# A change to a kernel

A Trainium2 kernel in raw Bass. Each change is traced through the code before it is run; then its result is given, and at the end why.

## The kernel

This version passes the check below. Parts that the changes do not touch are left out, as marked.

~~~python
from contextlib import ExitStack
import concourse.bass as bass
from concourse import mybir
fp32 = mybir.dt.float32
int32 = mybir.dt.int32
bf16 = mybir.dt.bfloat16
fp32r = mybir.dt.float32r
ALU = mybir.AluOpType
ACT = mybir.ActivationFunctionType
NP = 128
B, F, K = 2048, 26, 32
H = 128
ND = 16
N1, N2 = 512, 256
TILES = B // NP
Q = NP // K
GROUPS = NP // Q
HALF = GROUPS // 2
UNIT = 2
UNITS = GROUPS // UNIT
BANK = 512
HF = F // 2
def tri(r):
    return r * (r + 1) // 2
NPAIR = tri(HF)
CONST = NPAIR
FIELD0 = 96
ROWS = FIELD0 + HF
ONE = F
TS = F + 1
LOW = 64
UPPER = CONST + 1 - LOW
SMALL = 7
TALL = 10
P28, N28 = 0, HF - 1
NU_LAST, MU_SMALL, MU_TALL = 0, 1, 1 + SMALL
P1, N1S = P28 + N28, 4
CROSS = [(0, 4), (4, 7), (7, 10), (10, 13)]
ONE_UPPER = [(1, 3), (2, 3)]
NPACK = P1 + N1S
KP = 96 + UPPER
V_ONE, V_P1 = 0, 1
V_OTHER = V_P1 + N1S
V_OWN = V_OTHER + HF
V_P28 = V_OWN + HF - SMALL
NV = V_P28 + N28
PARTS = 3
SHORTS = 3
def short_fields(rows):
    return sorted(sorted(range(F), key=lambda f: rows[f])[:SHORTS])
def build(nc, dense_ctx, ids, short_ids, tables, W_top1, b_top1, W_top2, b_top2, W_top3, W1, b1, W2, b2, out):
    ctx = ExitStack()
    with ctx:
        def sb(name, shape, dt=fp32):
            return ctx.enter_context(nc.sbuf_tensor(name, shape, dt))
        def sem(name):
            return ctx.enter_context(nc.semaphore(name))
        SHORT = short_fields([table.shape[0] for table in tables])
        SHORT_ROWS = tables[SHORT[0]].shape[0]
        assert all(tables[f].shape[0] == SHORT_ROWS for f in SHORT)
        CHUNK = max(n for n in range(1, NP + 1) if SHORT_ROWS % n == 0)
        CHUNKS = SHORT_ROWS // CHUNK
        idx = [sb(f"idx{n}", [NP, F], int32) for n in range(2)]
        emb = [sb(f"emb{n}", [NP, F * K]) for n in range(2)]
        embT = [sb(f"embT{n}", [NP, F * GROUPS]) for n in range(2)]
        diag = sb("diag", [NP, GROUPS, Q, F + 1])
        PAIRS_SIZE, PACK_SIZE = 2 * HALF * 2 * ROWS, 2 * NPACK * NP
        work = sb("work", [NP, PAIRS_SIZE + PACK_SIZE])
        pairs = work[:, 0:PAIRS_SIZE].rearrange("p (n g c x) -> p n g c x", n=2, g=HALF, c=2)
        packs = work[:, PAIRS_SIZE:PAIRS_SIZE + PACK_SIZE].rearrange("p (n s b) -> p n s b", n=2, s=NPACK)
        t_area = sb("t_area", [NP, 2 * 2 * TS * NP])
        tsum = t_area[:, :].rearrange("p (n s b) -> p n s b", n=2, s=2 * TS)
        v = sb("v", [NP, NV, H])
        ident = sb("ident", [NP, NP])
        top1_hi, top1_lo = (sb(f"top1_{part}", [NP, 2, N1], fp32r) for part in ("hi", "lo"))
        top1d = sb("top1d", [3 * K, N1 + N2], fp32r)
        top2_hi, top2_lo = (sb(f"top2_{part}", [NP, N1 // NP, N2], fp32r) for part in ("hi", "lo"))
        top3 = sb("top3", [NP, N2])
        b2k = sb("b2k", [NP, 1])
        denseT = sb("denseT", [3 * K, B], fp32r)
        z_hi, z_lo = (sb(f"z_{part}", [NP, 2, 2, NP], fp32r) for part in ("hi", "lo"))
        h1_hi, h1_lo = (sb(f"h1_{part}", [NP, 2, N1], fp32r) for part in ("hi", "lo"))
        y = sb("y", [NP, TILES])
        yT = sb("yT", [TILES, NP])[:, :]
        zero = sb("zero", [NP, 1])
        table_parts = sb("table_parts", [CHUNK, SHORTS, CHUNKS, PARTS, K], bf16)
        ids_all = sb("ids_all", [CHUNK, SHORTS, NP], int32)
        ids_left = sb("ids_left", [CHUNK, SHORTS, NP], bf16)
        onehot = sb("onehot", [CHUNK, CHUNKS, SHORTS, NP], bf16)
        first_row_int, first_row = sb("first_row_int", [NP, 1], int32), sb("first_row", [NP, 1])
        moved = work[:, 0:F * F * HF].rearrange("p (c x y z) -> p c x y z", c=2, x=HF, y=F)
        assert F * F * HF <= PAIRS_SIZE + PACK_SIZE
        T_SIZE = 2 * TS * NP
        cut = [0, 0]
        def part_of_tsum(n, size):
            cut[n] += size
            assert cut[n] <= T_SIZE
            return t_area[:, n * T_SIZE + cut[n] - size:n * T_SIZE + cut[n]]
        w2raw = part_of_tsum(0, H * F).rearrange("p (i m) -> p i m", m=F)
        w1raw = part_of_tsum(0, F * F).rearrange("p (r c) -> p r c", c=F)
        w2T = part_of_tsum(1, F * H).rearrange("p (m h) -> p m h", h=H)
        w1p = part_of_tsum(1, 2 * (NPAIR + 1)).rearrange("p (c x) -> p c x", c=2)
        w1s = [part_of_tsum(1, F * HF).rearrange("p (y z) -> p y z", y=F) for c in range(2)]
        top1_raw = part_of_tsum(0, 2 * N1).rearrange("p (a n) -> p a n", a=2)
        extra0 = sb("extra0", [NP, F, NPAIR])
        raw_tables, raw_left = (part_of_tsum(0, SHORTS * CHUNKS * K)[0:CHUNK, :].rearrange("p (j c k) -> p j c k", j=SHORTS, c=CHUNKS)
                                for n in range(2))
        extra = [extra0[:, :, :], part_of_tsum(1, F * NPAIR).rearrange("p (y x) -> p y x", y=F)]
        dense, dense_hi, dense_lo = (v[:, s:s + TILES * K // H, :].rearrange("p s (t c) -> p (s t) c", c=K)
                                     for s in (0, 4, 8))
        top_raw = v[0:3 * K, 12:12 + (N1 + N2) // H, :].rearrange("p s h -> p (s h)")
        assert 12 + (N1 + N2) // H <= V_OWN
        assert F * F * HF <= PAIRS_SIZE + PACK_SIZE // 2
        top2_raw = packs[:, 1, 0:8, :].rearrange("p (a s) b -> p a (s b)", a=N1 // NP)
        dense_hiT, dense_loT = (packs[:, 1, s:s + TILES * K // NP, :].rearrange("p s (t c) -> p (s t) c", c=K)
                                for s in (8, 12))
        psum = ctx.enter_context(nc.psum_tensor("psum", [NP, 8, BANK], fp32))
        T_BANKS = 3
        z_ps, h2_ps, rows_ps = (psum[:, n, :] for n in (3, 6, 7))
        yT_ps = rows_ps
        h1_ps = psum[:, 4:6, :].rearrange("p c (a n b) -> p (c a) n b", n=2, b=NP)
        w1_in, w2_in, b1_in, b2_in = sem("w1_in"), sem("w2_in"), sem("b1_in"), sem("b2_in")
        dense_in, top_in = sem("dense_in"), sem("top_in")
        idx_in = [sem(f"idx_in{n}") for n in range(2)]
        gathered = [[sem(f"gathered{n}_{c}") for c in range(2)] for n in range(2)]
        short_in = sem("short_in")
        ids_in = sem("ids_in")
        rows_known = sem("rows_known")
        left_ready = sem("left_ready")
        onehot_ready = sem("onehot_ready")
        rows_full, rows_ready = sem("rows_full"), sem("rows_ready")
        ident_zero, ident_ready = sem("ident_zero"), sem("ident_ready")
        zero_ready, diag_zero = sem("zero_ready"), sem("diag_zero")
        v_zero, packs_zero = sem("v_zero"), sem("packs_zero")
        dense_pad = sem("dense_pad")
        dense_ready = sem("dense_ready")
        dve_own = sem("dve_own")
        sym_ready = sem("sym_ready")
        prep_full = sem("prep_full")
        prep_out = sem("prep_out")
        extra_ready = sem("extra_ready")
        consts_ready = sem("consts_ready")
        embT_ready, diag_ready = sem("embT_ready"), sem("diag_ready")
        pairs_ready = sem("pairs_ready")
        pieces_out, packs_ready = sem("pieces_out"), sem("packs_ready")
        t_full, t_out = sem("t_full"), sem("t_out")
        z_full, z_out = sem("z_full"), sem("z_out")
        h1_full, h1_out = sem("h1_full"), sem("h1_out")
        top1_in, top1_ready = sem("top1_in"), sem("top1_ready")
        top2_in, top2_ready = sem("top2_in"), sem("top2_ready")
        z_lo_ready, h1_lo_ready = sem("z_lo_ready"), sem("h1_lo_ready")
        h2_full, y_ready = sem("h2_full"), sem("y_ready")
        yT_full, yT_ready = sem("yT_full"), sem("yT_ready")
        stored = sem("stored")
        def rows_in(i, n, c):
            short = sum(f // HF == c for f in SHORT)
            return 16 * (HF - short) * (i + 1) + (16 * short if n == 0 else 0)
        w2T_jobs = [range(m, min(m + 4, F)) for m in range(0, F, 4)]
        v_jobs = [([("one", c, 0, CONST + 1 - c) for c in range(2)],
# ... lines 160 to 164 left out
        for c in range(2):
            for lo in range(0, HF, 4):
                hi = min(lo + 4, HF)
                at = (32 * 2 * c, V_P28 + lo) if lo < N28 else (32 * (2 * c + 1), V_P28 + NU_LAST)
                v_jobs.append(([("other", c, nu, CONST + 1) for nu in range(lo, hi)],
                               [(0, hi - lo, 0, LOW, LOW * c, V_OTHER + lo), (0, hi - lo, LOW, CONST + 1, *at)]))
            for lo in range(0, HF, 4):
                moves = []
                for mu in range(lo, min(lo + 4, HF)):
                    rows = tri(mu + 1)
                    if mu < SMALL:
                        moves.append((mu - lo, 1, 0, rows, 32 * (2 * c + 1), V_P28 + MU_SMALL + mu))
                        continue
                    moves.append((mu - lo, 1, 0, min(rows, LOW), LOW * c, V_OWN + mu - SMALL))
                    if mu >= TALL:
                        moves.append((mu - lo, 1, LOW, rows, 32 * (2 * c + 1), V_P28 + MU_TALL + mu - TALL))
                v_jobs.append(([("own", c, mu, tri(mu + 1)) for mu in range(lo, min(lo + 4, HF))], moves))
        AFTER_W2T = len(w2T_jobs)
        AFTER_MOVED = AFTER_W2T + F
        AFTER_V0 = AFTER_MOVED + (JOBS_W1 + len(v_jobs)) // 2
        PREPS = AFTER_MOVED + len(v_jobs)
        def prep_bank(n):
            return psum[:, 4 + n % 4, :]
        block = ctx.enter_context(nc.Block())
        @block.sync
        def _(eng):
            def load_idx(t, n):
                eng.dma_start(idx[n][:, :], ids[bass.ts(t, NP), :]).then_inc(idx_in[n], 16)
            def load_ids_all(t):
                src = short_ids[:, bass.ts(t, NP)].rearrange("(o j) b -> o j b", o=1)
                eng.dma_start(ids_all[:, :, :], src.broadcast_to([CHUNK, SHORTS, NP])).then_inc(ids_in, 16)
            load_idx(0, 0)
            load_idx(1, 1)
            eng.dma_start(w1raw.rearrange("p r c -> p (r c)"), W1.rearrange("h r c -> h (r c)")).then_inc(w1_in, 16)
            eng.dma_start(w2raw.rearrange("p i m -> p (i m)"), W2.rearrange("h i m -> h (i m)")).then_inc(w2_in, 16)
            for j in range(SHORTS):
                eng.dma_start(raw_tables[:, j].rearrange("p c k -> p (c k)"),
                              tables[SHORT[j]].rearrange("(p c) k -> p (c k)", c=CHUNKS)).then_inc(short_in, 16)
            load_ids_all(1)
            for c in range(2):
                eng.dma_start(w1p[:, c, NPAIR:NPAIR + 1], b1.rearrange("(h o) -> h o", o=1)).then_inc(b1_in, 16)
            eng.dma_start(b2k[:, :], b2.rearrange("(h o) -> h o", o=1)).then_inc(b2_in, 16)
            eng.wait_ge(dense_pad, 1)
            eng.dma_start(dense[:, :, 0:ND], dense_ctx.rearrange("(t p) c -> p t c", p=NP)).then_inc(dense_in, 16)
            eng.dma_start(top1_raw, W_top1[0:2 * H, :].rearrange("(a p) n -> p a n", p=NP)).then_inc(top1_in, 16)
            for at in (0, K, 2 * K):
                eng.dma_start(top_raw[at:at + ND, 0:N1], W_top1[2 * H:2 * H + ND, :]).then_inc(top_in, 16)
                eng.dma_start(top_raw[at + ND:at + ND + 1, N1:N1 + N2], b_top2.rearrange("(o n) -> o n", o=1)).then_inc(top_in, 16)
                eng.dma_start(top_raw[at + ND:at + ND + 1, 0:N1], b_top1.rearrange("(o n) -> o n", o=1)).then_inc(top_in, 16)
            eng.dma_start(top3[:, :], W_top3.rearrange("n o -> o n").broadcast_to([NP, N2])).then_inc(top_in, 16)
            eng.dma_start(top2_raw, W_top2.rearrange("(a p) n -> p a n", p=NP)).then_inc(top2_in, 16)
            def next_ids(i, n):
                t = 2 * i + n
                eng.wait_ge(embT_ready, 2 * t - 2)
                load_idx(t, n)
                load_ids_all(t)
            with eng.Fori(1, TILES // 2) as i:
                for n in range(2):
                    next_ids(i, n)
            eng.wait_ge(yT_ready, 1)
            eng.dma_start(out.rearrange("(t p) o -> t (p o)", p=NP), yT).then_inc(stored, 16)
            eng.wait_ge(stored, 16)
        LOADS_TOP = 10
        @block.gpsimd
        def _(eng):
            eng.memset(ident[:, :], 0.0).then_inc(ident_zero, 1)
            eng.wait_ge(ident_zero, 1)
            eng.affine_select(out=ident[:, :], in_=ident[:, :], compare_op=ALU.not_equal, fill=1.0, base=0,
                              pattern=[[-1, NP]], channel_multiplier=1).then_inc(ident_ready, 1)
            eng.iota(first_row_int[:, :], pattern=[[0, 1]], base=0, channel_multiplier=CHUNKS).then_inc(rows_known, 1)
            def gather(i, n):
                eng.wait_ge(idx_in[n], 16 * i + 16)
                eng.nop(nofuse=True)
                for f in range(F):
                    if f in SHORT and not (isinstance(i, int) and 2 * i + n == 0):
                        continue
                    eng.indirect_dma_start(
                        emb[n][:, f * K:(f + 1) * K], None, tables[f],
                        bass.IndirectOffsetOnAxis(ap=idx[n][:, f:f + 1], axis=0),
                    ).then_inc(gathered[n][f // HF], 16)
            gather(0, 0)
            gather(0, 1)
            with eng.Fori(1, TILES // 2) as i:
                for n in range(2):
                    eng.wait_ge(embT_ready, 2 * (2 * i + n - 1))
                    gather(i, n)
        @block.vector
        def _(eng):
            own = 0
            nc.vector.memset(zero[:, :], 0.0).then_inc(zero_ready, 1)
            nc.vector.memset(top_raw[:, :], 0.0)
            nc.vector.memset(dense, 1.0).then_inc(dense_pad, 1)
            eng.wait_ge(w1_in, 16)
            diagonal = w1raw.rearrange("p r c -> p (r c)")[:, 0:F * F:F + 1]
            nc.vector.tensor_scalar(diagonal, diagonal, 0.5, None, ALU.mult).then_inc(dve_own, 1)
            own += 1
            eng.wait_ge(dve_own, own)
            w1t = w1raw.rearrange("p r c -> p c r")
            for c in range(2):
                mine = slice(HF * c, HF * c + HF)
                for o in range(2):
                    rows = slice(HF * (c ^ o), HF * (c ^ o) + HF)
                    nc.vector.tensor_tensor(w1s[c][:, HF * o:HF * o + HF, :], w1raw[:, rows, mine],
                                            w1t[:, rows, mine], ALU.add)
                for r in range(HF):
                    rows, cols = HF * c + r, slice(HF * c, HF * c + r + 1)
                    last = nc.vector.tensor_tensor(w1p[:, c, tri(r):tri(r) + r + 1], w1raw[:, rows, cols],
                                                   w1t[:, rows, cols], ALU.add)
            last.then_inc(sym_ready, 1)
            eng.wait_ge(diag_zero, 1)
            for q in range(Q):
                part = slice(K * q, K * q + K)
                nc.vector.memset(diag[part, :, q, ONE], 1.0)
            eng.wait_ge(dense_in, 16)
            nc.vector.tensor_copy(dense_hi.bitcast(fp32r), dense).then_inc(dve_own, 1)
            own += 1
            eng.wait_ge(dve_own, own)
            nc.vector.tensor_tensor(dense_lo, dense, dense_hi, ALU.subtract)
            nc.vector.transpose(dense_hiT.rearrange("p t c -> p (t c)"), dense_hi.rearrange("p t c -> p (t c)"))\
                .then_inc(dve_own, 1)
            own += 1
            eng.wait_ge(dve_own, own)
            nc.vector.transpose(dense_loT.rearrange("p t c -> p (t c)"), dense_lo.rearrange("p t c -> p (t c)"))\
                .then_inc(dve_own, 1)
            own += 1
            eng.wait_ge(dve_own, own)
            eng.wait_ge(top_in, 16 * LOADS_TOP)
            nc.vector.tensor_copy(top1d[:, :], top_raw[:, :]).then_inc(dve_own, 1)
            own += 1
            eng.wait_ge(dve_own, own)
            nc.vector.tensor_tensor(top1d[K:2 * K, :], top_raw[K:2 * K, :], top1d[K:2 * K, :].bitcast(fp32), ALU.subtract)
            nc.vector.memset(v[:, V_P1:V_P1 + N1S, :], 0.0)
            eng.wait_ge(b2_in, 16)
            nc.vector.tensor_scalar(b2k[:, :], b2k[:, :], float(K), None, ALU.mult).then_inc(consts_ready, 1)
            def make_onehot(t):
                eng.wait_ge(ids_in, 16 * t)
                nc.vector.tensor_scalar(ids_left[:, :, :], ids_all[:, :, :], first_row[0:CHUNK, 0:1], None,
                                        ALU.subtract).then_inc(left_ready, 1)
                eng.wait_ge(left_ready, t)
                for c in range(CHUNKS):
                    last = nc.vector.tensor_scalar(onehot[:, c], ids_left[:, :, :], float(c), None, ALU.is_equal)
                last.then_inc(onehot_ready, 1)
            def make_rows(t, n):
                eng.wait_ge(rows_full, t)
                for j, f in enumerate(SHORT):
                    last = nc.vector.tensor_reduce(
                        emb[n][:, f * K:f * K + K],
                        rows_ps[:, j * PARTS * K:(j + 1) * PARTS * K].rearrange("p (a k) -> p k a", a=PARTS),
                        mybir.AxisListType.X, ALU.add)
                last.then_inc(rows_ready, 1)
            eng.wait_ge(rows_known, 1)
            nc.vector.tensor_copy(first_row[:, :], first_row_int[:, :])
            eng.wait_ge(short_in, 16 * SHORTS)
            rest = raw_tables
            for part in range(PARTS):
                nc.vector.tensor_copy(table_parts[:, :, :, part, :], rest).then_inc(dve_own, 1)
                own += 1
                eng.wait_ge(dve_own, own)
                if part + 1 < PARTS:
                    nc.vector.tensor_tensor(raw_left, rest, table_parts[:, :, :, part, :], ALU.subtract).then_inc(dve_own, 1)
                    own += 1
                    eng.wait_ge(dve_own, own)
                    rest = raw_left
            for c in range(2):
                eng.wait_ge(prep_out, AFTER_W2T + HF * (c + 1))
                for x in range(HF):
                    halves = moved[:, c, x, x:F, x]
                    last = nc.vector.tensor_scalar(halves, halves, 0.5, None, ALU.mult)
                last.then_inc(dve_own, 1)
                own += 1
                eng.wait_ge(dve_own, own)
                by_x = moved[:, c].rearrange("p x y z -> p y z x")
                for r in range(HF):
# ... lines 338 to 348 left out
            def split_top1():
                eng.wait_ge(top1_in, 16)
                nc.vector.tensor_copy(top1_hi[:, :, :], top1_raw).then_inc(dve_own, 1)
                eng.wait_ge(dve_own, own_top1)
                nc.vector.tensor_tensor(top1_lo[:, :, :], top1_raw, top1_hi[:, :, :].bitcast(fp32), ALU.subtract)\
                    .then_inc(top1_ready, 1)
            def split_top2():
                eng.wait_ge(top2_in, 16)
                nc.vector.tensor_copy(top2_hi[:, :, :], top2_raw).then_inc(dve_own, 1)
                eng.wait_ge(dve_own, own_top2)
                nc.vector.tensor_tensor(top2_lo[:, :, :], top2_raw, top2_hi[:, :, :].bitcast(fp32), ALU.subtract)\
                    .then_inc(top2_ready, 1)
            def zero_packs():
                nc.vector.memset(packs[:, 0, :, :], 0.0).then_inc(dve_own, 1)
                eng.wait_ge(dve_own, own_zeros)
            def lay_out_dense(at, src):
                dst = denseT[at:at + K, :].rearrange("p (t q g) -> p q t g", q=Q, g=GROUPS)
                for q in range(Q):
                    last = nc.vector.tensor_copy(dst[:, q], src[K * q:K * q + K, :, :])
                last.then_inc(dense_ready, 1)
            def pack(t, n):
                if not (isinstance(t, int) and t < 2):
                    eng.wait_ge(z_full, t - 1)
                eng.wait_ge(t_out, UNITS * t + UNITS)
                for c in range(2):
                    first, second = 32 * 2 * c, 32 * (2 * c + 1)
# ... lines 375 to 396 left out
            def z_low(t, n):
                eng.wait_ge(z_out, t + 1)
                nc.vector.tensor_tensor(z_lo[:, 0, n, :], z_ps[:, 0:NP], z_hi[:, 0, n, :].bitcast(fp32), ALU.subtract)
                nc.vector.scalar_tensor_tensor(z_lo[:, 1, n, :], z_ps[:, NP:2 * NP], b2k[:, 0:1],
                                               z_hi[:, 1, n, :].bitcast(fp32), ALU.add, ALU.subtract)\
                    .then_inc(z_lo_ready, 1)
            def h1_low(t, n):
                eng.wait_ge(h1_out, t + 1)
                nc.vector.scalar_tensor_tensor(h1_lo[:, n, :].rearrange("p (a b) -> p a b", b=NP), h1_ps[:, :, n, :], 0.0,
                                               h1_hi[:, n, :].bitcast(fp32).rearrange("p (a b) -> p a b", b=NP),
                                               ALU.max, ALU.subtract).then_inc(h1_lo_ready, 1)
            def make_y(t):
                eng.wait_ge(h2_full, t + 1)
                nc.vector.scalar_tensor_tensor(h2_ps[:, 0:N2], h2_ps[:, 0:N2], 0.0, top3[:, :], ALU.max, ALU.mult,
                                               accum_out=y[:, bass.ds(t, 1)]).then_inc(y_ready, 1)
            def tile(t, i, n):
                if not (isinstance(t, int) and t < 1):
                    eng.wait_ge(rows_ready, t)
                e = embT[n][:, :].rearrange("p (m g) -> p g m", g=GROUPS)
                for c in range(2):
                    eng.wait_ge(gathered[n][c], rows_in(i, n, c))
                    if c == 0 and not (isinstance(t, int) and t < 2):
                        eng.wait_ge(diag_ready, 2 * t - 2)
                    nc.vector.transpose(embT[n][:, c * HF * K:(c + 1) * HF * K], emb[n][:, c * HF * K:(c + 1) * HF * K])\
                        .then_inc(embT_ready, 1)
                eng.wait_ge(embT_ready, 2 * t + 2)
                for half in range(2):
                    if not (isinstance(t, int) and t < 1):
                        eng.wait_ge(t_full, UNITS * t - UNITS + (UNITS // 2) * (half + 1))
                    g = slice(HALF * half, HALF * half + HALF)
                    for c in range(2):
                        for r in range(HF):
                            f = HF * c + r
                            last = nc.vector.tensor_tensor(pairs[:, half, :, c, tri(r):tri(r) + r + 1], e[:, g, HF * c:f + 1],
                                                           e[:, g, f:f + 1].broadcast_to([NP, HALF, r + 1]), ALU.mult)
                        if c == 0:
                            nc.vector.tensor_copy(pairs[:, half, :, 0, FIELD0:ROWS], e[:, g, 0:HF])
                        else:
                            last.then_inc(pairs_ready, 1)
                known = isinstance(t, int)
                if known and t == 0:
                    split_top1()
                    split_top2()
                    zero_packs()
                    for at, src in ((0, dense_hiT), (K, dense_hiT), (2 * K, dense_loT)):
                        lay_out_dense(at, src)
                if not known or t >= 2:
                    z_low(t - 2, n)
                if not known or t >= 4:
                    make_y(t - 4)
                if not known or t >= 1:
                    pack(t - 1, 1 - n)
                if known and t == 1:
                    eng.wait_ge(packs_zero, 1)
                if not known or t >= 3:
                    h1_low(t - 3, 1 - n)
                if not isinstance(t, int) or t + 1 < TILES:
                    make_rows(t + 1, 1 - n)
                if not isinstance(t, int) or t + 2 < TILES:
                    make_onehot(t + 2)
            make_onehot(1)
            for t in range(4):
                tile(t, t // 2, t % 2)
            with eng.Fori(2, TILES // 2 - 1) as i:
                for n in range(2):
                    tile(2 * i + n, i, n)
            for t in range(TILES - 2, TILES):
# ... lines 464 to 468 left out
            make_y(TILES - 3)
            z_low(TILES - 1, 1)
            for t in range(TILES - 2, TILES):
                h1_low(t, t % 2)
            for t in range(TILES - 2, TILES):
                make_y(t)
            eng.wait_ge(yT_full, 1)
            nc.vector.tensor_copy(yT, yT_ps[0:TILES, 0:NP]).then_inc(yT_ready, 1)
        @block.scalar
        def _(eng):
            eng.wait_ge(zero_ready, 1)
            nc.scalar.copy(diag[:, :, :, :].rearrange("p g q m -> p (g q m)"),
                           zero[:, :].broadcast_to([NP, GROUPS * Q * (F + 1)])).then_inc(diag_zero, 1)
            nc.scalar.copy(v[:, V_OWN:NV, :].rearrange("p s h -> p (s h)"), zero[:, :].broadcast_to([NP, (NV - V_OWN) * H]))\
                .then_inc(v_zero, 1)
            for n, ms in enumerate(w2T_jobs):
                eng.wait_ge(prep_full, n + 1)
                nc.scalar.copy(w2T[:, ms[0]:ms[-1] + 1, :].rearrange("p m h -> p (m h)"),
                               prep_bank(n)[:, 0:len(ms) * H]).then_inc(prep_out, 1)
            for x in range(F):
                n = AFTER_W2T + x
                eng.wait_ge(prep_full, n + 1)
                nc.scalar.copy(moved[:, x // HF, x % HF, x % HF:F, :].rearrange("p y z -> p (y z)"),
                               prep_bank(n)[:, 0:(F - x % HF) * HF]).then_inc(prep_out, 1)
            def v_out(lo, hi):
                for n in range(lo, hi):
                    eng.wait_ge(prep_full, n + 1)
                    for a, count, row, end, at, s in v_jobs[n - AFTER_MOVED][1]:
                        last = nc.scalar.copy(v[at:at + end - row, s:s + count, :],
                                              prep_bank(n)[row:end, a * H:(a + count) * H].rearrange("p (s h) -> p s h", h=H))
                    last.then_inc(prep_out, 1)
            def fill_diag(t, n, half, quadrants=range(Q)):
                eng.wait_ge(embT_ready, 2 * t + 2)
                if not (isinstance(t, int) and t < 1):
                    eng.wait_ge(t_full, UNITS * t - UNITS + (UNITS // 2) * (half + 1))
                g = slice(HALF * half, HALF * half + HALF)
                for q in quadrants:
                    part = slice(K * q, K * q + K)
                    last = nc.scalar.copy(diag[part, g, q, 0:F],
                                          embT[n][part, :].rearrange("p (m g) -> p g m", g=GROUPS)[:, g, :])
                if Q - 1 in quadrants:
                    last.then_inc(diag_ready, 1)
            def unit_out(t, n, u):
                if u == 0 and isinstance(t, int) and t == 0:
                    eng.wait_ge(top1_ready, 1)
                if u == 0 and not (isinstance(t, int) and t < 2):
                    eng.wait_ge(z_full, t - 1)
                    eng.wait_ge(packs_ready, t - 1)
                eng.wait_ge(t_full, UNITS * t + u + 1)
                src = psum[0:ROWS, u % T_BANKS, :].rearrange("p (b c) -> p b c", b=UNIT)
                src = src[:, :, 0:Q * 2 * TS].rearrange("p g (q s) -> p g q s", q=Q)
                dst = tsum[0:ROWS, n].rearrange("p s (q g) -> p g q s", q=Q)[:, UNIT * u:UNIT * u + UNIT]
                nc.scalar.copy(dst, src).then_inc(t_out, 1)
            def z_move(t, i, n):
                if not (isinstance(i, int) and i < 1):
                    eng.wait_ge(h1_full, i)
                eng.wait_ge(z_full, t + 1)
                nc.scalar.copy(z_hi[:, 0, n, :], z_ps[:, 0:NP])
                nc.scalar.activation(z_hi[:, 1, n, :], z_ps[:, NP:2 * NP], ACT.Identity, bias=b2k[:, 0:1]).then_inc(z_out, 1)
            def h1_move(t, i, n):
                if not (isinstance(t, int) and t < 2):
                    eng.wait_ge(h2_full, t - 1)
                eng.wait_ge(h1_full, i + 1)
                if n == 1:
                    eng.wait_ge(h1_lo_ready, t)
                nc.scalar.activation(h1_hi[:, n, :].rearrange("p (a b) -> p a b", b=NP), h1_ps[:, :, n, :],
                                     ACT.Relu).then_inc(h1_out, 1)
# ... lines 536 to 577 left out
        def _(eng):
            def free_bank(n):
                if n >= 4:
                    eng.wait_ge(prep_out, n - 3)
            eng.wait_ge(ident_ready, 1)
            eng.wait_ge(w2_in, 16)
            for n, ms in enumerate(w2T_jobs):
                free_bank(n)
                for a, m in enumerate(ms):
                    last = nc.tensor.transpose(prep_bank(n)[:, a * H:(a + 1) * H], w2raw[:, :, m], ident[:, :])
                last.then_inc(prep_full, 1)
            eng.wait_ge(sym_ready, 1)
            for x in range(F):
                n = AFTER_W2T + x
                eng.wait_ge(prep_out, max(n - 3, x // 4 + 1))
                nc.tensor.matmul(prep_bank(n)[:, 0:(F - x % HF) * HF], w2T[:, x, :],
                                 w1s[x // HF][:, x % HF:F, :].rearrange("p y z -> p (y z)"),
                                 start=True, stop=True).then_inc(prep_full, 1)
            def make_v():
                eng.wait_ge(b1_in, 32)
                for n, (columns, _) in enumerate(v_jobs, AFTER_MOVED):
# ... lines 599 to 601 left out
                    if n == AFTER_V0:
                        eng.wait_ge(extra_ready, 2)
                    for a, (what, c, third, rows) in enumerate(columns):
                        dst = prep_bank(n)[0:rows, a * H:(a + 1) * H]
                        if what == "one":
                            last = nc.tensor.matmul(dst, w1p[:, c, 0:rows], ident[:, :], start=True, stop=True)
                        elif what == "cross":
                            last = nc.tensor.matmul(dst, w1s[c][:, HF + third, 0:rows], ident[:, :], start=True, stop=True)
                        else:
                            y_local = third + HF * (what == "other")
                            m = HF * c + third if what == "own" else HF * (1 - c) + third
                            nc.tensor.matmul(dst, w1p[:, c, 0:rows], w2T[:, m, :], start=True, stop=False)
                            pr = min(rows, NPAIR)
                            last = nc.tensor.matmul(prep_bank(n)[0:pr, a * H:(a + 1) * H], extra[c][:, y_local, 0:pr],
                                                    ident[:, :], start=False, stop=True)
                    last.then_inc(prep_full, 1)
            def t_units(t, n, half):
                eng.wait_ge(pairs_ready, 2 * t + half + 1)
                eng.wait_ge(diag_ready, 2 * t + half + 1)
                for u in range(half * UNITS // 2, (half + 1) * UNITS // 2):
                    if u == 1 and (not isinstance(t, int) or t + 1 < TILES):
                        short_rows(t + 1)
                    before = u - T_BANKS if u >= T_BANKS else max(w for w in range(UNITS) if w % T_BANKS == u) - UNITS
                    if not (isinstance(t, int) and UNITS * t + before < 0):
                        eng.wait_ge(t_out, UNITS * t + before + 1)
                    for j in range(UNIT):
                        g = UNIT * u + j
# ... lines 629 to 631 left out
                        for c in range(2):
                            last = nc.tensor.matmul(dst[:, :, c * TS:(c + 1) * TS], pairs[:, half, g % HALF, c, :],
                                                    diag[:, g, :, :], start=True, stop=True)
                    last.then_inc(t_full, 1)
            def cin(t, n):
                eng.wait_ge(packs_ready, t + 1)
                if isinstance(t, int) and t == 0:
                    eng.wait_ge(prep_out, PREPS)
                else:
# ... lines 641 to 652 left out
            def short_rows(t):
                eng.wait_ge(onehot_ready, t)
                if isinstance(t, int) and t == 1:
                    eng.wait_ge(prep_out, PREPS)
                else:
                    eng.wait_ge(rows_ready, t - 1)
                for j in range(SHORTS):
                    for c in range(CHUNKS):
                        last = nc.tensor.matmul(rows_ps[:, j * PARTS * K:(j + 1) * PARTS * K], onehot[:, c, j, :],
                                                table_parts[:, j, c].rearrange("p a k -> p (a k)"),
                                                start=(c == 0), stop=(c == CHUNKS - 1))
                last.then_inc(rows_full, 1)
            def layer1(i):
                if isinstance(i, int) and i == 0:
                    eng.wait_ge(dense_ready, 3)
                    eng.wait_ge(top1_ready, 1)
                else:
                    eng.wait_ge(h1_lo_ready, 2 * i)
                eng.wait_ge(z_out, 2 * i + 2)
                for a in range(N1 // NP):
                    dst = h1_ps[:, a, :, :].rearrange("p n b -> p (n b)")
                    cols = slice(a * NP, (a + 1) * NP)
                    nc.tensor.matmul(dst, top1d[:, cols], denseT[:, bass.ts(i, 2 * NP)], start=True, stop=False)
                    for top1, z in ((top1_hi, z_hi), (top1_lo, z_hi), (top1_hi, z_lo)):
                        if a == 0 and z is z_lo:
                            eng.wait_ge(z_lo_ready, 2 * i + 2)
                        for s in range(2):
                            last = nc.tensor.matmul(dst, top1[:, s, cols], z[:, s, :, :].rearrange("p n b -> p (n b)"),
                                                    start=False, stop=(z is z_lo and s == 1))
                last.then_inc(h1_full, 1)
            def layer2(t, n):
                eng.wait_ge(h1_out, t + 1)
                if isinstance(t, int) and t == 0:
                    eng.wait_ge(top2_ready, 1)
                else:
                    eng.wait_ge(y_ready, t)
                dst = h2_ps[:, 0:N2]
                nc.tensor.matmul(dst, denseT[:, 0:NP], top1d[:, N1:N1 + N2], start=True, stop=False)
                for h1, top2 in ((h1_hi, top2_hi), (h1_hi, top2_lo), (h1_lo, top2_hi)):
                    if h1 is h1_lo:
                        eng.wait_ge(h1_lo_ready, t + 1)
                    for s in range(N1 // NP):
                        last = nc.tensor.matmul(dst, h1[:, n, s * NP:(s + 1) * NP], top2[:, s, :], start=False,
                                                stop=(h1 is h1_lo and s == N1 // NP - 1))
                last.then_inc(h2_full, 1)
            def step(t, i, n):
# ... lines 699 to 705 left out
                if not known or 3 <= t < TILES:
                    layer2(t - 3, 1 - n)
                if not known or t >= 1:
                    cin(t - 1, 1 - n)
                if known and t == TILES - 1:
                    layer2(t - 2, 1)
            eng.wait_ge(consts_ready, 1)
            eng.wait_ge(top_in, 16 * LOADS_TOP)
            make_v()
            for t in range(4):
                step(t, t // 2, t % 2)
            with eng.Fori(2, TILES // 2 - 1) as i:
                for n in range(2):
                    step(2 * i + n, i, n)
            for t in range(TILES - 2, TILES + 1):
                step(t, t // 2, t % 2)
            layer1(TILES // 2 - 1)
            for n in range(2):
                layer2(TILES - 2 + n, n)
            eng.wait_ge(y_ready, TILES)
            nc.tensor.transpose(yT_ps[0:TILES, 0:NP], y[:, :], ident[:, :]).then_inc(yT_full, 1)
def kernel(**inputs):
    import numpy as np
    import concourse.bacc as bacc
    from concourse.bass_utils import run_bass_kernel_spmd
    nc = bacc.Bacc("TRN2", target_bir_lowering=False, num_devices=1)
    arrays = {}
    def dram(name):
        a = np.ascontiguousarray(inputs[name])
        arrays[f"in_{name}"] = a
        return nc.dram_tensor(f"in_{name}", a.shape, mybir.dt.from_np(a.dtype), kind="ExternalInput").ap()
    out = nc.dram_tensor("out_y", (B, 1), fp32, kind="ExternalOutput").ap()
    rows = [inputs[f"tbl_{f}"].shape[0] for f in range(F)]
    inputs["short_ids"] = np.asarray(inputs["ids"])[:, short_fields(rows)].T
    build(nc, dram("dense_ctx"), dram("ids"), dram("short_ids"), [dram(f"tbl_{f}") for f in range(F)],
          dram("W_top1"), dram("b_top1"), dram("W_top2"), dram("b_top2"), dram("W_top3"),
          dram("L0_rec_W1"), dram("L0_rec_b1"), dram("L0_rec_W2"), dram("L0_rec_b2"), out)
    r = run_bass_kernel_spmd(nc, [arrays], core_ids=[0])
    return r.results[0]["out_y"]
~~~

## The check

Each version is built for the chip and then run in the instruction-level simulator with its race detector on. The run must end, and the outputs must be finite and agree with the reference within bounds. A version can fail by a data race, a semaphore race, a deadlock, NaN or inf, wrong values, a read of memory that it has not written, or a refusal by the build. The simulator fills memory that was never written with NaN and refuses most reads of bytes that still belong to an earlier tile.

## Change 1, to the kernel above

~~~diff
--- before.py
+++ after.py
@@ -45,7 +45,7 @@
 V_P28 = V_OWN + HF - SMALL
 NV = V_P28 + N28
 PARTS = 3
-SHORTS = 3
+SHORTS = 5
 def short_fields(rows):
     return sorted(sorted(range(F), key=lambda f: rows[f])[:SHORTS])
 def build(nc, dense_ctx, ids, short_ids, tables, W_top1, b_top1, W_top2, b_top2, W_top3, W1, b1, W2, b2, out):
@@ -60,7 +60,7 @@
         assert all(tables[f].shape[0] == SHORT_ROWS for f in SHORT)
         CHUNK = max(n for n in range(1, NP + 1) if SHORT_ROWS % n == 0)
         CHUNKS = SHORT_ROWS // CHUNK
-        idx = [sb(f"idx{n}", [NP, F], int32) for n in range(2)]
+        idx = sb("idx", [NP, TILES * F], int32)
         emb = [sb(f"emb{n}", [NP, F * K]) for n in range(2)]
         embT = [sb(f"embT{n}", [NP, F * GROUPS]) for n in range(2)]
         diag = sb("diag", [NP, GROUPS, Q, F + 1])
@@ -81,12 +81,12 @@
         z_hi, z_lo = (sb(f"z_{part}", [NP, 2, 2, NP], fp32r) for part in ("hi", "lo"))
         h1_hi, h1_lo = (sb(f"h1_{part}", [NP, 2, N1], fp32r) for part in ("hi", "lo"))
         y = sb("y", [NP, TILES])
-        yT = sb("yT", [TILES, NP])[:, :]
         zero = sb("zero", [NP, 1])
         table_parts = sb("table_parts", [CHUNK, SHORTS, CHUNKS, PARTS, K], bf16)
         ids_all = sb("ids_all", [CHUNK, SHORTS, NP], int32)
         ids_left = sb("ids_left", [CHUNK, SHORTS, NP], bf16)
-        onehot = sb("onehot", [CHUNK, CHUNKS, SHORTS, NP], bf16)
+        onehot_area = sb("onehot", [NP, CHUNKS * SHORTS * NP], bf16)
+        onehot = onehot_area[0:CHUNK, :].rearrange("p (c j b) -> p c j b", c=CHUNKS, j=SHORTS)
         first_row_int, first_row = sb("first_row_int", [NP, 1], int32), sb("first_row", [NP, 1])
         moved = work[:, 0:F * F * HF].rearrange("p (c x y z) -> p c x y z", c=2, x=HF, y=F)
         assert F * F * HF <= PAIRS_SIZE + PACK_SIZE
@@ -102,10 +102,13 @@
         w1p = part_of_tsum(1, 2 * (NPAIR + 1)).rearrange("p (c x) -> p c x", c=2)
         w1s = [part_of_tsum(1, F * HF).rearrange("p (y z) -> p y z", y=F) for c in range(2)]
         top1_raw = part_of_tsum(0, 2 * N1).rearrange("p (a n) -> p a n", a=2)
-        extra0 = sb("extra0", [NP, F, NPAIR])
-        raw_tables, raw_left = (part_of_tsum(0, SHORTS * CHUNKS * K)[0:CHUNK, :].rearrange("p (j c k) -> p j c k", j=SHORTS, c=CHUNKS)
-                                for n in range(2))
-        extra = [extra0[:, :, :], part_of_tsum(1, F * NPAIR).rearrange("p (y x) -> p y x", y=F)]
+        raw_tables = part_of_tsum(0, SHORTS * CHUNKS * K)[0:CHUNK, :].rearrange("p (j c k) -> p j c k", j=SHORTS, c=CHUNKS)
+        onehot_words = onehot_area[:, :].bitcast(fp32)
+        raw_left = onehot_words[0:CHUNK, 0:SHORTS * CHUNKS * K]
+        raw_left = raw_left.rearrange("p (j c k) -> p j c k", j=SHORTS, c=CHUNKS)
+        extra = [onehot_words[:, 0:F * NPAIR].rearrange("p (y x) -> p y x", y=F),
+                 part_of_tsum(1, F * NPAIR).rearrange("p (y x) -> p y x", y=F)]
+        dense_raw = part_of_tsum(1, TILES * ND).rearrange("p (t c) -> p t c", c=ND)
         dense, dense_hi, dense_lo = (v[:, s:s + TILES * K // H, :].rearrange("p s (t c) -> p (s t) c", c=K)
                                      for s in (0, 4, 8))
         top_raw = v[0:3 * K, 12:12 + (N1 + N2) // H, :].rearrange("p s h -> p (s h)")
@@ -117,11 +120,10 @@
         psum = ctx.enter_context(nc.psum_tensor("psum", [NP, 8, BANK], fp32))
         T_BANKS = 3
         z_ps, h2_ps, rows_ps = (psum[:, n, :] for n in (3, 6, 7))
-        yT_ps = rows_ps
         h1_ps = psum[:, 4:6, :].rearrange("p c (a n b) -> p (c a) n b", n=2, b=NP)
         w1_in, w2_in, b1_in, b2_in = sem("w1_in"), sem("w2_in"), sem("b1_in"), sem("b2_in")
         dense_in, top_in = sem("dense_in"), sem("top_in")
-        idx_in = [sem(f"idx_in{n}") for n in range(2)]
+        idx_in = sem("idx_in")
         gathered = [[sem(f"gathered{n}_{c}") for c in range(2)] for n in range(2)]
         short_in = sem("short_in")
         ids_in = sem("ids_in")
@@ -132,7 +134,7 @@
         ident_zero, ident_ready = sem("ident_zero"), sem("ident_ready")
         zero_ready, diag_zero = sem("zero_ready"), sem("diag_zero")
         v_zero, packs_zero = sem("v_zero"), sem("packs_zero")
-        dense_pad = sem("dense_pad")
+        top_zero = sem("top_zero")
         dense_ready = sem("dense_ready")
         dve_own = sem("dve_own")
         sym_ready = sem("sym_ready")
@@ -150,7 +152,6 @@
         top2_in, top2_ready = sem("top2_in"), sem("top2_ready")
         z_lo_ready, h1_lo_ready = sem("z_lo_ready"), sem("h1_lo_ready")
         h2_full, y_ready = sem("h2_full"), sem("y_ready")
-        yT_full, yT_ready = sem("yT_full"), sem("yT_ready")
         stored = sem("stored")
         def rows_in(i, n, c):
             short = sum(f // HF == c for f in SHORT)
@@ -188,13 +189,10 @@
         block = ctx.enter_context(nc.Block())
         @block.sync
         def _(eng):
-            def load_idx(t, n):
-                eng.dma_start(idx[n][:, :], ids[bass.ts(t, NP), :]).then_inc(idx_in[n], 16)
             def load_ids_all(t):
                 src = short_ids[:, bass.ts(t, NP)].rearrange("(o j) b -> o j b", o=1)
                 eng.dma_start(ids_all[:, :, :], src.broadcast_to([CHUNK, SHORTS, NP])).then_inc(ids_in, 16)
-            load_idx(0, 0)
-            load_idx(1, 1)
+            eng.dma_start(idx[:, :], ids.rearrange("(p t) f -> p (t f)", p=NP)).then_inc(idx_in, 16)
             eng.dma_start(w1raw.rearrange("p r c -> p (r c)"), W1.rearrange("h r c -> h (r c)")).then_inc(w1_in, 16)
             eng.dma_start(w2raw.rearrange("p i m -> p (i m)"), W2.rearrange("h i m -> h (i m)")).then_inc(w2_in, 16)
             for j in range(SHORTS):
@@ -204,25 +202,21 @@
             for c in range(2):
                 eng.dma_start(w1p[:, c, NPAIR:NPAIR + 1], b1.rearrange("(h o) -> h o", o=1)).then_inc(b1_in, 16)
             eng.dma_start(b2k[:, :], b2.rearrange("(h o) -> h o", o=1)).then_inc(b2_in, 16)
-            eng.wait_ge(dense_pad, 1)
-            eng.dma_start(dense[:, :, 0:ND], dense_ctx.rearrange("(t p) c -> p t c", p=NP)).then_inc(dense_in, 16)
+            eng.dma_start(dense_raw.rearrange("p t c -> p (t c)"), dense_ctx.rearrange("(p t) c -> p (t c)", p=NP))\
+                .then_inc(dense_in, 16)
             eng.dma_start(top1_raw, W_top1[0:2 * H, :].rearrange("(a p) n -> p a n", p=NP)).then_inc(top1_in, 16)
+            eng.wait_ge(top_zero, 1)
             for at in (0, K, 2 * K):
                 eng.dma_start(top_raw[at:at + ND, 0:N1], W_top1[2 * H:2 * H + ND, :]).then_inc(top_in, 16)
                 eng.dma_start(top_raw[at + ND:at + ND + 1, N1:N1 + N2], b_top2.rearrange("(o n) -> o n", o=1)).then_inc(top_in, 16)
                 eng.dma_start(top_raw[at + ND:at + ND + 1, 0:N1], b_top1.rearrange("(o n) -> o n", o=1)).then_inc(top_in, 16)
             eng.dma_start(top3[:, :], W_top3.rearrange("n o -> o n").broadcast_to([NP, N2])).then_inc(top_in, 16)
             eng.dma_start(top2_raw, W_top2.rearrange("(a p) n -> p a n", p=NP)).then_inc(top2_in, 16)
-            def next_ids(i, n):
-                t = 2 * i + n
+            for t in range(2, TILES):
                 eng.wait_ge(embT_ready, 2 * t - 2)
-                load_idx(t, n)
                 load_ids_all(t)
-            with eng.Fori(1, TILES // 2) as i:
-                for n in range(2):
-                    next_ids(i, n)
-            eng.wait_ge(yT_ready, 1)
-            eng.dma_start(out.rearrange("(t p) o -> t (p o)", p=NP), yT).then_inc(stored, 16)
+            eng.wait_ge(y_ready, TILES)
+            eng.dma_start(out.rearrange("(p t) o -> p (t o)", p=NP), y[:, :]).then_inc(stored, 16)
             eng.wait_ge(stored, 16)
         LOADS_TOP = 10
         @block.gpsimd
@@ -232,28 +226,29 @@
             eng.affine_select(out=ident[:, :], in_=ident[:, :], compare_op=ALU.not_equal, fill=1.0, base=0,
                               pattern=[[-1, NP]], channel_multiplier=1).then_inc(ident_ready, 1)
             eng.iota(first_row_int[:, :], pattern=[[0, 1]], base=0, channel_multiplier=CHUNKS).then_inc(rows_known, 1)
-            def gather(i, n):
-                eng.wait_ge(idx_in[n], 16 * i + 16)
-                eng.nop(nofuse=True)
+            def gather(t):
+                n = t % 2
                 for f in range(F):
-                    if f in SHORT and not (isinstance(i, int) and 2 * i + n == 0):
+                    if f in SHORT and t > 0:
                         continue
                     eng.indirect_dma_start(
                         emb[n][:, f * K:(f + 1) * K], None, tables[f],
-                        bass.IndirectOffsetOnAxis(ap=idx[n][:, f:f + 1], axis=0),
+                        bass.IndirectOffsetOnAxis(ap=idx[:, t * F + f:t * F + f + 1], axis=0),
                     ).then_inc(gathered[n][f // HF], 16)
-            gather(0, 0)
-            gather(0, 1)
-            with eng.Fori(1, TILES // 2) as i:
-                for n in range(2):
-                    eng.wait_ge(embT_ready, 2 * (2 * i + n - 1))
-                    gather(i, n)
+            eng.wait_ge(idx_in, 16)
+            eng.nop(nofuse=True)
+            for t in range(TILES):
+                if t >= 2:
+                    eng.wait_ge(embT_ready, 2 * (t - 1))
+                    eng.nop(nofuse=True)
+                gather(t)
         @block.vector
         def _(eng):
             own = 0
             nc.vector.memset(zero[:, :], 0.0).then_inc(zero_ready, 1)
-            nc.vector.memset(top_raw[:, :], 0.0)
-            nc.vector.memset(dense, 1.0).then_inc(dense_pad, 1)
+            nc.vector.memset(top_raw[:, :], 0.0).then_inc(top_zero, 1)
+            nc.vector.memset(dense, 1.0).then_inc(dve_own, 1)
+            own += 1
             eng.wait_ge(w1_in, 16)
             diagonal = w1raw.rearrange("p r c -> p (r c)")[:, 0:F * F:F + 1]
             nc.vector.tensor_scalar(diagonal, diagonal, 0.5, None, ALU.mult).then_inc(dve_own, 1)
@@ -276,6 +271,9 @@
                 part = slice(K * q, K * q + K)
                 nc.vector.memset(diag[part, :, q, ONE], 1.0)
             eng.wait_ge(dense_in, 16)
+            nc.vector.tensor_copy(dense[:, :, 0:ND], dense_raw).then_inc(dve_own, 1)
+            own += 1
+            eng.wait_ge(dve_own, own)
             nc.vector.tensor_copy(dense_hi.bitcast(fp32r), dense).then_inc(dve_own, 1)
             own += 1
             eng.wait_ge(dve_own, own)
@@ -435,6 +433,8 @@
                             last.then_inc(pairs_ready, 1)
                 known = isinstance(t, int)
                 if known and t == 0:
+                    eng.wait_ge(prep_full, AFTER_V0)
+                    make_onehot(1)
                     split_top1()
                     split_top2()
                     zero_packs()
@@ -454,7 +454,6 @@
                     make_rows(t + 1, 1 - n)
                 if not isinstance(t, int) or t + 2 < TILES:
                     make_onehot(t + 2)
-            make_onehot(1)
             for t in range(4):
                 tile(t, t // 2, t % 2)
             with eng.Fori(2, TILES // 2 - 1) as i:
@@ -472,8 +471,6 @@
                 h1_low(t, t % 2)
             for t in range(TILES - 2, TILES):
                 make_y(t)
-            eng.wait_ge(yT_full, 1)
-            nc.vector.tensor_copy(yT, yT_ps[0:TILES, 0:NP]).then_inc(yT_ready, 1)
         @block.scalar
         def _(eng):
             eng.wait_ge(zero_ready, 1)
@@ -619,7 +616,8 @@
                 eng.wait_ge(pairs_ready, 2 * t + half + 1)
                 eng.wait_ge(diag_ready, 2 * t + half + 1)
                 for u in range(half * UNITS // 2, (half + 1) * UNITS // 2):
-                    if u == 1 and (not isinstance(t, int) or t + 1 < TILES):
+                    early = UNITS // 2 + 1 if isinstance(t, int) and t == 0 else 1
+                    if u == early and (not isinstance(t, int) or t + 1 < TILES):
                         short_rows(t + 1)
                     before = u - T_BANKS if u >= T_BANKS else max(w for w in range(UNITS) if w % T_BANKS == u) - UNITS
                     if not (isinstance(t, int) and UNITS * t + before < 0):
@@ -722,8 +720,6 @@
             layer1(TILES // 2 - 1)
             for n in range(2):
                 layer2(TILES - 2 + n, n)
-            eng.wait_ge(y_ready, TILES)
-            nc.tensor.transpose(yT_ps[0:TILES, 0:NP], y[:, :], ident[:, :]).then_inc(yT_full, 1)
 def kernel(**inputs):
     import numpy as np
     import concourse.bacc as bacc
@@ -736,7 +732,8 @@
         return nc.dram_tensor(f"in_{name}", a.shape, mybir.dt.from_np(a.dtype), kind="ExternalInput").ap()
     out = nc.dram_tensor("out_y", (B, 1), fp32, kind="ExternalOutput").ap()
     rows = [inputs[f"tbl_{f}"].shape[0] for f in range(F)]
-    inputs["short_ids"] = np.asarray(inputs["ids"])[:, short_fields(rows)].T
+    by_tile = np.asarray(inputs["ids"])[:, short_fields(rows)].reshape(NP, TILES, SHORTS)
+    inputs["short_ids"] = by_tile.transpose(2, 1, 0).reshape(SHORTS, B)
     build(nc, dram("dense_ctx"), dram("ids"), dram("short_ids"), [dram(f"tbl_{f}") for f in range(F)],
           dram("W_top1"), dram("b_top1"), dram("W_top2"), dram("b_top2"), dram("W_top3"),
           dram("L0_rec_W1"), dram("L0_rec_b1"), dram("L0_rec_W2"), dram("L0_rec_b2"), out)
~~~

### Trace

1. The diff in order.
 - SHORTS goes from 3 to 5, which touches table_parts, ids_all, ids_left, onehot and the columns of rows_ps.
 - idx becomes one [NP, TILES*F] buffer with one semaphore and one load.
 - yT, its PSUM view and its semaphores go; y is stored directly.
 - onehot becomes a view of onehot_area, which also holds raw_left and extra[0].
 - dense_raw is added in half 1 of t_area; dense_pad goes and top_zero comes.
 - Sync unrolls the ids loads for t = 2..15.
 - Gpsimd unrolls the gathers.
 - Vector copies dense_raw into dense, and make_onehot(1) moves from before tile(0) into it, behind a wait on prep_full.
 - The tensor engine delays short_rows(1) to u = UNITS//2+1; the final transpose goes.
 - The host permutes short_ids.

2. Capacity. rows_ps holds 5·3·32 = 480 fp32 columns, inside a 512-column bank. T_SIZE = 2·27·128 = 6912. Half 1 of t_area: 3328 + 184 + 676 + 2366 + 256 = 6810, which fits. Half 0 has 3328 + 676 + 1024 = 5028 plus 160·CHUNKS. The passing code fitted 192·CHUNKS there, so CHUNKS is at most 9, and now at most 1440 is added: 6468 fits. extra[0] needs 2366 words of 320·CHUNKS, so CHUNKS must be 8 or more. The table sizes are not printed, nor is the equality of the five shortest tables; 1000 rows would give CHUNK 125 and CHUNKS 8, hence 2560 words.

3. SBUF bytes per partition with CHUNKS 8: idx 1664, emb and embT 13312, diag 13824, work 44288, t_area 55296, v 18432, ident 512, top1 8192, top1d 3072, top2 8192, top3 1024, denseT 8192, z 4096, h1 8192, y 64, table_parts 7680, ids_all 2560, ids_left 1280, onehot 10240, and about 20 for the small ones. The sum is about 210132, below the 212992 the Trainium skill's SBUF page gives as usable (about 208 KiB). The margin is near 2.8 KB, so space closes.

4. Do row orders agree? ids, dense_ctx and out all use `(p t)`, so row p·16+t is partition p of tile t. by_tile reshapes to (128, 16, 5) and transposes to (5, 16, 128), so column t·128+p is the same row. They agree. y is complete when y_ready reaches TILES, and sync waits for that.

5. Dense start: `memset(dense, 1.0)` increments dve_own, and the wait after the diagonal covers it (own = 2). The copy of dense_raw comes after dense_in 16 and is waited for before the dense_hi cast. top_raw is loaded only after top_zero. Both close.

6. Gathers. Tile 0 fetches all 26 fields; later tiles skip SHORT. rows_in(0,0,c) = 16·(13−short) + 16·short = 208; rows_in(0,1,c) = 16·(13−short). For t = 2 the wait is embT_ready 2, after tile 0's transposes of emb[0]. The counts match; the idx load is waited for once and never overwritten.

7. Do the three uses of onehot_area collide? raw_left's last read is the part-2 copy, followed by a dve_own wait, before the extra code on the same queue. Which lines write extra[0] is left out. Its readers are the c = 0 "other" and "own" jobs. After the JOBS_W1 jobs come 4 + 4 jobs per c, so AFTER_V0 = AFTER_MOVED + JOBS_W1 + 8 is just past c = 0. `eng.wait_ge(prep_full, AFTER_V0)` thus follows the last extra[0] read; the tensor engine page states matmuls complete in program order. The area is safe.

8. Can that new wait deadlock? No cycle appears in the printed lines.

9. Who protects ids_all now that make_onehot(1) has moved? Sync issues `load_ids_all(1)` early, then for t = 2 `eng.wait_ge(embT_ready, 2 * t - 2)`, which is embT_ready ≥ 2, then `load_ids_all(2)` into the same buffer. Formerly make_onehot(1) stood ahead of tile(0) on vector, so its read of ids_all preceded the transposes that raise embT_ready to 2, and its ids_in wait also placed load 1's completion before load 2.

10. In the new order, tile 0 does: the two transposes (embT_ready becomes 2), the multiplications for pairs of both halves, the wait for prep_full AFTER_V0, and only then make_onehot(1), which waits ids_in ≥ 16 and reads ids_all. Could another sync wait hold load 2 back? Those before it are top_zero only; the loads between have no waits. At embT_ready 2 the load is free to start, while vector still has all of pairs ahead. Load 2's write is therefore unordered with the tensor_scalar read of ids_all.

11. The middle and end: tile t calls make_onehot(t+2), and load_ids_all(t+3) waits 2(t+3)−2 = 2t+4, the transposes of tile t+1, later on vector. For t = 5 that is 14, given by tile 6. At the last load, t = 15 waits 28, given by tile 13, after tile 12's make_onehot(14). Only the first reuse is exposed.

12. A second effect: ids_in ≥ 16 can now be met by increments of load 1 and load 2 mixed, and the values read may be tile 2's ids, which would give wrong short rows for tile 1. Both follow from the same missing order. Load 2's conflicting write comes before vector reaches that wait, so the memory conflict is met first.

13. Forecast: the lost order on ids_all exists on every schedule, since no printed wait links make_onehot(1) to load_ids_all(2). A semaphore race on ids_in and wrong values rank behind it. A build refusal from unprinted table sizes or the bf16-to-fp32 bitcast remains possible, without a printed line supporting it. A data race is expected.

Verdict before the run: it fails with a data race (chance of passing: 6 in 100).

### Result

The version failed with a semaphore race.

~~~text
SemaphoreRace: DVE (I-1413) waits for semaphore $112 ids_in >= 16, which can be met by SP (I-60) (incremented it to 16) and also by SP (I-79) (incremented it to 32): on hardware the wait may pass after either.
~~~

## Trying a fix

Steps 9 to 12 found it: DVE I-1413 is the `ids_in >= 16` wait of `make_onehot(1)`, SP I-60 likely load 1, SP I-79 likely load 2. `embT_ready` no longer covers the read of `ids_all`; `left_ready >= t - 1` does, for every reuse.

~~~diff
--- before.py
+++ after.py
@@ -214,5 +214,5 @@
             eng.dma_start(top2_raw, W_top2.rearrange("(a p) n -> p a n", p=NP)).then_inc(top2_in, 16)
             for t in range(2, TILES):
-                eng.wait_ge(embT_ready, 2 * t - 2)
+                eng.wait_ge(left_ready, t - 1)
                 load_ids_all(t)
             eng.wait_ge(y_ready, TILES)
~~~

`left_ready` reaches t - 1 only after `make_onehot(t - 1)` has waited for its load and read `ids_all`, so load t follows both. No cycle arises: `make_onehot(1)` needs only load 1, and `make_onehot(2)` comes later in tile 0. Loads may now start before the transposes, which do not touch `ids_all`. A fault hidden behind the first, in the new sharing of `onehot_area` or in left-out lines, is the remaining risk; a pass is likely. Chance of passing: 88 in 100.

The patched version passed the check.

The pass confirms that waiting on `left_ready` orders each load behind the last read of `ids_all`; the patched version was not run on a chip. It cures the fault and keeps the late `make_onehot(1)`. "Loads may now start before the transposes" holds from load 3 on; load 2 now starts after tile 0's transposes and `make_onehot(1)`. No other printed place needs the same mend.

## Why change 1 failed

The check refused this wait because its count could be met by the increment of either of two loads, as its message states. A later load's increment is safe when it is ordered after the wait, or after the increments that the wait counted; here it was ordered after neither. In the passing kernel the early call put vector's wait on `ids_in` and its read of `ids_all` ahead of the transposes that release the next load.

A chip is at risk too: the second load may overwrite `ids_all` before it is read.

The trace in hindsight. Steps 9 and 10 reached the cause, and step 12 described the reported wait: ids_in >= 16 "can now be met by increments of load 1 and load 2 mixed". The error was the ranking in steps 12 and 13: "the memory conflict is met first" was assumed from when load 2 may write, without asking which check fires first, and step 13 put the semaphore race behind the data race for that reason. On vector the ambiguous wait stands before the `tensor_scalar` that reads `ids_all`, so the semaphore fault could stop the run before that read.

Step 11's "Only the first reuse is exposed" holds for the vector order: tile 0's `make_onehot(2)` precedes tile 1's transposes, which release load 3 at embT_ready 4. The memory overlap ranked first is absent from the patched version, whose `left_ready` wait orders load 2 after the read.

To carry over. When a consumer of a single DMA buffer is moved later on its queue, recheck what releases the next load into it; if that signal now comes before the consumer's wait, and nothing orders the next load's increment after that of the load waited for, the shared completion semaphore is ambiguous at that wait, before the overwritten read is reached.
